# A change to a kernel

A Trainium2 kernel in raw Bass. Each change is traced through the code before it is run; then its result is given, and at the end why.

## The inputs

From the reference program:

~~~python
kernel_name = 'mk_adaln_d1_jaxref_r8_2fb08e'
~~~

The reference program's inputs, by name, type and shape:

~~~text
L0_attn_x: float32 [8, 1024, 128]
L0_attn_enc_q: float32 [8, 128, 16]
L0_attn_enc_v: float32 [8, 128, 16]
L0_attn_metric_w1: float32 [128, 64]
L0_attn_metric_b1: float32 [64]
L0_attn_metric_w2: float32 [64, 128]
L0_attn_metric_b2: float32 [128]
L0_attn_base_metric: float32 [8, 16]
L0_attn_hebb_U: float32 [8, 16, 4]
L0_attn_hebb_V: float32 [8, 4, 16]
L0_attn_decoder: float32 [128, 128]
L0_ffn_Wr: float32 [8, 128]
L0_ffn_A: float32 [8, 64, 128]
L0_ffn_Bw: float32 [8, 128, 64]
L0_c: float32 [8, 128]
L0_wmod: float32 [128, 768]
~~~

## The kernel

This version passes the check below. Parts that the changes do not touch are left out, as marked.

~~~python
from contextlib import ExitStack
import numpy as np
import concourse.bass as bass
from concourse import mybir
ALU = mybir.AluOpType
ACT = mybir.ActivationFunctionType
F32 = mybir.dt.float32
BF16 = mybir.dt.bfloat16
AX_X = mybir.AxisListType.X
P = 128
NB, T, D = 8, 1024, 128
NH, HD = 8, 16
WIN, TOPK = 64, 32
RANK = 4
NE, ER = 8, 64
NR, NG = 4, 2
TP = T + WIN
CH = P
NCH = NB * T // CH
CPB = T // CH
HALF = 512
VD = HD + 1
HW = WIN // 2
QH0 = WIN
QW = 2 * HD
B0 = WIN + QW
PW = B0 + WIN
SW = 3 * B0
NBLK = T // WIN + 1
VP = 2 * VD
NT = 17
BIG = 1e30
GONE = -3e38
KEEP = -16.0
EPS_LN = 1e-5
GATE2 = 0.2 * 0.2
C_ID = 0
C_MASK = C_ID + P
C_OWN = C_MASK + PW
C_ROW = C_OWN + 2 * CH
C_SELN = C_ROW + 3
C_SELQ = C_SELN + NG * NH
C_SELE = C_SELQ + NR * HD
C_BLK = C_SELE + HD
C_EXP = C_BLK + NG * NR
C_END = C_EXP + NE * ER
# ... lines 47 to 52 left out
    before = np.where(j > i, 0.0, BIG)
# ... lines 54 to 74 left out
def counting():
    jp, j = np.arange(WIN)[:, None], np.arange(WIN)[None, :]
    eye, after = (jp == j).astype(np.float32), (jp >= j).astype(np.float32)
    below, equal = 97.0 * eye - 1.0, 33.0 * eye - after
    m = np.zeros((P, 2, P), np.float32)
    for a in range(2):
        rows = slice(a * WIN, (a + 1) * WIN)
        m[rows, 0, rows] = 0.5 * (equal - below)
        m[rows, 1, rows] = -0.5 * equal
    return m
def adaln_block(nc, x, encq, encv, w1, b1, w2, b2, base, hebu, hebv, dec, wr, amat, bmat, cin, wmod, consts, counts, out):
    ctx = ExitStack()
    def sb(name, shape, dt=F32):
        return ctx.enter_context(nc.sbuf_tensor(name, shape, dt))
    def sem(name):
        return ctx.enter_context(nc.semaphore(name))
    with ctx:
# ... lines 92 to 115 left out
        bias = sb("bias", [P, 7])
# ... lines 117 to 134 left out
        key = sb("key", [P, 2, NH * WIN])
# ... lines 136 to 160 left out
        low_high = modn_all[:, 0:NH * WIN].rearrange("p (u h j) -> p u h j", u=2, h=NH)
        top = sb("top", [P, 2, NH, NT])
# ... lines 163 to 168 left out
        count_f = big[:, 1, 1, 0:2 * P]
        vst = sb("vst", [P, NBLK, 4, VP])
        qh = sb("qh", [P, 4, NH, 2 * HD])
        cst = sb("cst", [P, 2, NH, VD])
        den = sb("den", [P, 2, NH])
        rden = sb("rden", [P, 2, NH])
        n2 = sb("n2", [P, 4, NH])
        lnn = sb("lnn", [P, NH])
        rnn = sb("rnn", [P, 2, NH])
        gat = sb("gat", [P, 4, NH])
        hsc = sb("hsc", [P, NH])
        t1 = sb("t1", [P, NH * HD])
        t2 = sb("t2", [P, NH * HD])
        osp = sb("osp", [P, 2, NH * HD])
        oT = sb("oT", [P, 2, CH])
        xs = sb("xs", [P, 4, D])
        x2 = sb("x2", [P, 2, D])
# ... lines 186 to 193 left out
        psD = ctx.enter_context(nc.psum_tensor("psD", [P, 4, 512], F32))
        psW = ctx.enter_context(nc.psum_tensor("psW", [P, 2, 512], F32))
        psC = ctx.enter_context(nc.psum_tensor("psC", [P, 512], F32))
        psX = ctx.enter_context(nc.psum_tensor("psX", [P, 512], F32))
        pH = psD[:].rearrange("p r (g x) -> p (r g) x", g=NG)
        pA, pB = pH[:, :, 0:WIN], pH[:, :, B0:PW]
        pQH = pH[:, :, QH0:B0]
        pXT, pV = psW[:, 0], psW[:, 0]
        pDT, pZ = psW[:, 1], psW[:, 1]
        pHigh = psW[:, 1, 0:NH * NT]
        pC = psC[:, 0:8 * VP]
        pN = psW[0:2 * NH, 0, 3 * WIN:6 * WIN]
        pNN = psW[:, 0, 6 * WIN:6 * WIN + NH]
        pN2 = psX[:, 0:P]
# ... lines 208 to 267 left out
        n2_ready = sem("n2_ready")
        gat_ready = sem("gat_ready")
        lnn_done = sem("lnn_done")
        rnn_ready = sem("rnn_ready")
        rows_in = [sem("rows_in0"), sem("rows_in1")]
        dist_ready = sem("dist_ready")
        qhs_ready = sem("qhs_ready")
        outer_ready = sem("outer_ready")
        d2_ready = sem("d2_ready")
        pair_done = sem("pair_done")
        picked = sem("picked")
        top_set = sem("top_set")
        high_done = sem("high_done")
        theta_ready = sem("theta_ready")
        diff_ready = sem("diff_ready")
        dT_ready = sem("dT_ready")
# ... lines 284 to 289 left out
        w_ready = sem("w_ready")
        wab_ready = sem("wab_ready")
        v_ready = sem("v_ready")
        vst_ready = sem("vst_ready")
        c_ready = sem("c_ready")
        cst_ready = sem("cst_ready")
        den_done = sem("den_done")
        rden_ready = sem("rden_ready")
        mix_step = sem("mix_step")
        osp_ready = sem("osp_ready")
        po_ready = sem("po_ready")
        oT_ready = sem("oT_ready")
        att_ready = sem("att_ready")
        nm_done = sem("nm_done")
        rs_done = sem("rs_done")
# ... lines 305 to 315 left out
        def need(eng, s, value):
            if value > 0:
                eng.wait_ge(s, value)
        ROWS_IN = 16 * (NR + NG + NG)
        FIRST, LAST = -3, NCH + 3
        def steps(step, routing=None):
            for i in range(FIRST, LAST + 1):
                if routing and i <= 1:
                    routing(i)
                step(i)
        def there(k):
            return 0 <= k < NCH
        def column(k):
            return k * CH + (k // CPB) * WIN
        def new_blocks(k):
            c = k % CPB
            return [2 * c + n for n in range(3) if n or c == 0]
# ... lines 333 to 355 left out
            def step(i):
                k = i + 3
                if there(k):
                    s, c0 = k % 2, column(k)
                    need(sync, dist_ready, k - 1)
                    for r in range(NR):
                        rows = slice(32 * r, 32 * r + HD + 1)
                        sync.dma_start(tst[rows, s], qT_all[rows, :, c0 + WIN:c0 + WIN + CH]).then_inc(rows_in[s], 16)
                    sync.wait_ge(nst_ready, k + 1)
                    sync.wait_ge(s_ready, k + 1)
                    for g in range(NG):
                        sync.dma_start(sst[HD:P:32, s, g].rearrange("p (n x) -> p n x", n=3)[:, :, 0:WIN],
                                       nst[g:NH:NG, s].rearrange("p (n x) -> p n x", n=3)).then_inc(rows_in[s], 16)
                    for g in range(NG):
                        sync.dma_start(tst[HD + 1:P:32, s, g], nst[g:NH:NG, s, WIN:3 * WIN]).then_inc(rows_in[s], 16)
                k = i + 1
                if there(k):
                    need(sync, att_ready, k - 3)
                    sync.dma_start(xs[:, k % 4], xc[:, k]).then_inc(xs_in[k % 4], 16)
                k = i - 4
                if there(k):
                    sync.wait_ge(yo_ready, k + 1)
                    sync.dma_start(oc[:, k], yo[:, k % 2]).then_inc(out_in[k % 2], 16)
# ... lines 379 to 386 left out
        def _(pool):
            links = [0]
            def link(ins):
                links[0] += 1
                ins.then_inc(pool_chain, 1)
                pool.wait_ge(pool_chain, links[0])
# ... lines 393 to 405 left out
            nc.gpsimd.tensor_copy(windows[:, :, :, 0:HD], con[:, C_SELE:C_SELE + HD].unsqueeze(1).unsqueeze(1)
                                  .broadcast_to([P, 2 * NG, 2, HD])).then_inc(ones_set, 1)
            nc.gpsimd.tensor_copy(ident_bf[:], ident).then_inc(bf_set, 1)
            nc.gpsimd.tensor_copy(mask_bf[:], con[:, C_MASK:C_MASK + PW]).then_inc(bf_set, 1)
            pool.wait_ge(count_in, 16)
            nc.gpsimd.tensor_copy(count_bf[:].rearrange("p m j -> p (m j)"), count_f).then_inc(bf_set, 1)
            pool.wait_ge(wts_in, 16 * 13)
            pool.wait_ge(ones_set, 1)
# ... lines 414 to 419 left out
            for b in range(NB):
                c0 = b * TP
                pool.wait_ge(hT_ready, 2 * b + 1)
                nc.gpsimd.tensor_copy(hT_all[:, bass.ds(c0, WIN)],
                                      hT_all[:, bass.ds(c0 + WIN, 1)].broadcast_to([P, WIN])).then_inc(pads_ready, 1)
                pool.wait_ge(q_ready, 4 * b + 2)
                nc.gpsimd.tensor_copy(qT_all[:, :, bass.ds(c0, WIN)],
                                      qT_all[:, :, bass.ds(c0 + WIN, 1)].broadcast_to([P, NG, WIN])).then_inc(pads_ready, 1)
            pool.wait_ge(pads_ready, 2 * NB)
            pool.wait_ge(q_ready, 4 * NB)
# ... lines 430 to 433 left out
            nc.gpsimd.tensor_copy(selm[:, :, :, NH:2 * NH],
                                  seln.unsqueeze(1).broadcast_to([P, NB, NG, NH])).then_inc(selm_ready, 1)
            def step(i):
                k = i - 1
# ... lines 438 to 445 left out
                if there(k):
                    b, c0 = k // CPB, column(k)
                    win = qT_all[:, :, c0:c0 + 3 * WIN]
                    need(pool, pn_ready, k)
                    nc.gpsimd.tensor_tensor(sqs[:], win, win, ALU.mult).then_inc(opnd_ready, 1)
                    need(pool, dist_ready, k - 1)
                    nc.gpsimd.tensor_tensor(sst[:, k % 2].rearrange("p g (n x) -> p g n x", n=3)[:, :, :, 0:WIN],
# ... lines 453 to 456 left out
                if there(k):
                    pool.wait_ge(nm_done, k + 1)
                    pool.wait_ge(rs_done, k + 1)
                    need(pool, pn2_ready, k - 1)
                    nc.gpsimd.tensor_scalar(n_c[:, k % 2], x2[:, k % 2], nm_c[:, k % 2:k % 2 + 1], rs_c[:, k % 2:k % 2 + 1],
                                            ALU.add, ALU.mult).then_inc(nc_ready, 1)
                k = i + 1
                if there(k):
                    pool.wait_ge(n2_ready, k + 1)
                    need(pool, mix_step, 4 * (k - 4) + 1)
                    nc.gpsimd.tensor_scalar(gat[:, k % 4], n2[:, k % 4], GATE2, 0.1, ALU.is_gt, ALU.mult).then_inc(gat_ready, 1)
                k = i - 2
                if there(k):
                    s, s4 = k % 2, k % 4
                    q, hb = qh[:, s4, :, 0:HD], qh[:, s4, :, HD:2 * HD]
                    h3 = "p (h e) -> p h e"
                    pool.wait_ge(rnn_ready, k + 1)
                    pool.wait_ge(gat_ready, k + 1)
                    need(pool, mix_step, 4 * k)
                    nc.gpsimd.tensor_tensor(hsc[:], gat[:, s4], rnn[:, s], ALU.mult).then_inc(mix_step, 1)
                    pool.wait_ge(mix_step, 4 * k + 1)
                    nc.gpsimd.tensor_tensor(t2[:].rearrange(h3, h=NH), hb, hsc[:].unsqueeze(2).broadcast_to([P, NH, HD]),
                                            ALU.mult).then_inc(mix_step, 1)
                    pool.wait_ge(rden_ready, k + 1)
                    need(pool, osp_ready, k)
                    nc.gpsimd.tensor_tensor(t1[:].rearrange(h3, h=NH), cst[:, s, :, 0:HD],
                                            rden[:, s].unsqueeze(2).broadcast_to([P, NH, HD]), ALU.mult).then_inc(mix_step, 1)
                    pool.wait_ge(mix_step, 4 * k + 3)
                    nc.gpsimd.tensor_tensor(t1[:], t1[:], t2[:], ALU.add).then_inc(mix_step, 1)
                    need(pool, po_ready, k - 1)
                    pool.wait_ge(mix_step, 4 * k + 4)
                    nc.gpsimd.tensor_tensor(osp[:, s].rearrange(h3, h=NH), t1[:].rearrange(h3, h=NH), q,
                                            ALU.mult).then_inc(osp_ready, 1)
                k = i - 1
                if there(k):
                    pool.wait_ge(w_ready, k + 1)
                    need(pool, c_ready, k - 1)
                    for v, part in enumerate((of_own, of_before)):
                        nc.gpsimd.tensor_tensor(wab[:, k % 2, v].rearrange("p (r t) -> p r t", r=4),
                                                wsel.rearrange("p (r t) -> p r t", r=4),
                                                part.unsqueeze(1).broadcast_to([P, 4, CH]), ALU.mult).then_inc(wab_ready, 1)
            def routing(i):
                if i == 0:
                    pool.wait_ge(r0_dve, 10)
                    for kt in range(2, 4):
                        nc.gpsimd.tensor_tensor(bsc[:, kt], b_sb[:, kt].unsqueeze(1).broadcast_to([P, NB, D]),
                                                gate_er[:, kt].unsqueeze(2).broadcast_to([P, NB, D]), ALU.mult).then_inc(bsc_ready, 1)
                if i == 1:
                    pool.wait_ge(pG_ready, 2)
            steps(step, routing)
        @block.scalar
        def _(act):
            act.preload_act_table_set("natural_log_exp_and_others")
            act.wait_ge(c_in, 32)
            nc.scalar.activation(ec[:], c_sb[:], ACT.Exp, scale=-1.0).then_inc(ec_ready, 1)
            act.wait_ge(bias_set, 7)
            def logvar(n, u):
                act.wait_ge(mv_ready, 4 * n + 4)
                nc.scalar.activation(rs_p[:, u], mv_p[:, u, :, 1], ACT.Ln, bias=bias[:, 0:1]).then_inc(lnv_p, 1)
            def invstd(n, u):
                act.wait_ge(lnv_p, n + 1)
                nc.scalar.activation(rs_p[:, u], rs_p[:, u], ACT.Exp, scale=-0.5).then_inc(rs_ready, 1)
            for n in range(2):
                logvar(n, n)
                invstd(n, n)
            act.wait_ge(pmod_ready, 1)
            nc.scalar.activation(modT[:].rearrange("p j b -> p (j b)"), psC[:, 0:6 * NB], ACT.Copy).then_inc(modT_ready, 1)
            act.wait_ge(pmod_ready, 2)
            for j in range(2):
                nc.scalar.activation(modn[:, j * 384:(j + 1) * 384], psW[0:NB, j, 0:384], ACT.Copy).then_inc(modn_ready, 1)
            act.wait_ge(modT_ready, 2)
            act.wait_ge(con_in, 16)
            def columns(n):
                return bass.ds((n // 2) * TP + WIN + (n % 2) * HALF, HALF)
            def to_hT(n, u):
                b = n // 2
                act.wait_ge(pT_ready, n + 1)
                nc.scalar.activation(hT_all[:, columns(n)], psW[:, u % 2], ACT.Identity, bias=modT[:, 0, bass.ds(b, 1)],
                                     scale=modT[:, 1, bass.ds(b, 1)]).then_inc(hT_ready, 1)
            def to_q(n, u):
                for g in range(NG):
                    act.wait_ge(pq_ready, 2 * n + g + 1)
                    nc.scalar.activation(qT_all[:, g, columns(n)], psD[:, 2 * (u % 2) + g], ACT.Relu,
                                         bias=con[:, C_ROW + 2:C_ROW + 3],
                                         accum_out=qsum[:, g, u % 2, bass.ds(n // 2, 1)]).then_inc(q_ready, 1)
            to_hT(0, 0)
            act.wait_ge(pheb_ready, 2)
            for g in range(NG):
                nc.scalar.activation(selheb[:, g, 1], psX[:, 256 + g * 64:320 + g * 64], ACT.Copy).then_inc(selheb_ready, 1)
            for s in range(2):
                windows = sst[:, s].rearrange("p g (n x) -> p g n x", n=3)[:, :, 0:2, QH0:B0]
                heb = psX[:, 384:384 + NG * HD].rearrange("p (g e) -> p g e", g=NG)
                nc.scalar.activation(windows[:, :, :, HD:QW], heb.unsqueeze(2).broadcast_to([P, NG, 2, HD]),
                                     ACT.Copy).then_inc(selheb_ready, 1)
            logvar(2, 2)
            invstd(2, 2)
# ... lines 553 to 566 left out
            act.wait_ge(pm1_ready, 1)
            nc.scalar.activation(h1[:], psX[0:64, 0:NB], ACT.Gelu, bias=b1_sb[:]).then_inc(h1_ready, 1)
            act.wait_ge(p0_ready, 1)
            nc.scalar.activation(z8[:, 0:2].rearrange("p a b -> p (a b)"), psW[0:NB, 1, 0:256], ACT.Copy).then_inc(r0_act, 1)
            nc.scalar.activation(z8[:, 2], psW[0:NB, 1, 256:384], ACT.Relu).then_inc(r0_act, 1)
            act.preload_act_table_set("natural_log_exp_and_others")
            act.wait_ge(z_ready, 1)
            nc.scalar.activation(sp[:, 1], sp[:, 0], ACT.Abs).then_inc(sp_act, 1)
            act.wait_ge(sp_act, 1)
            nc.scalar.activation(sp[:, 2], sp[:, 1], ACT.Exp, scale=-1.0).then_inc(sp_act, 1)
            act.wait_ge(r0_dve, 1)
            nc.scalar.activation(s8[:, 2], s8[:, 1], ACT.Ln).then_inc(r0_act, 1)
            act.wait_ge(r0_act, 3)
            nc.scalar.activation(s8[:, 3], s8[:, 2], ACT.Exp, scale=-0.5).then_inc(r0_act, 1)
            act.wait_ge(sp_dve, 1)
            nc.scalar.activation(sp[:, 4], sp[:, 3], ACT.Ln).then_inc(sp_act, 1)
            def routing(i):
                if i == -2:
                    act.wait_ge(r0_dve, 4)
                    nc.scalar.activation(s8[:, 7, 0:1], s8[:, 6, 1:2], ACT.Ln, bias=bias[0:NB, 0:1]).then_inc(r0_act, 1)
                    act.wait_ge(r0_act, 5)
                    nc.scalar.activation(s8[:, 7, 1:2], s8[:, 7, 0:1], ACT.Exp, scale=-0.5).then_inc(r0_act, 1)
                    act.wait_ge(r0_dve, 7)
                    nc.scalar.activation(s8[:, 11], s8[:, 8], ACT.Exp, bias=s8[:, 10, 0:1]).then_inc(r0_act, 1)
            def step(i):
                k = i - 4
                if there(k):
                    s = k % 2
                    act.wait_ge(mvc_ready, k + 1)
                    need(act, nc_ready, k - 1)
                    need(act, rs_done, k)
                    nc.scalar.activation(lv_c[:], mv_c[:, s, 1:2], ACT.Ln, bias=bias[:, 0:1]).then_inc(lnc_done, 1)
                    nc.scalar.activation(nm_c[:, s:s + 1], mv_c[:, s, 0:1], ACT.Copy, scale=-1.0).then_inc(nm_done, 1)
                    act.wait_ge(lnc_done, k + 1)
                    nc.scalar.activation(rs_c[:, s:s + 1], lv_c[:], ACT.Exp, scale=-0.5).then_inc(rs_done, 1)
                k = i - 1
                if there(k):
                    act.wait_ge(n2_ready, k + 1)
                    need(act, mix_step, 4 * (k - 2) + 1)
                    need(act, rnn_ready, k)
                    nc.scalar.activation(lnn[:], n2[:, k % 4], ACT.Ln, bias=bias[:, 6:7]).then_inc(lnn_done, 1)
                    act.wait_ge(lnn_done, k + 1)
                    nc.scalar.activation(rnn[:, k % 2], lnn[:], ACT.Exp, scale=-0.5).then_inc(rnn_ready, 1)
                k = i + 1
                if there(k):
                    act.wait_ge(dist_ready, k + 1)
                    need(act, osp_ready, k - 3)
                    nc.scalar.activation(qh[:, k % 4], pQH, ACT.Copy).then_inc(qhs_ready, 1)
                    need(act, diff_ready, k - 1)
                    need(act, xT_ready, k - 1)
                    nc.scalar.activation(key[:, k % 2].rearrange("p (h j) -> p h j", h=NH), pA, ACT.Relu).then_inc(outer_ready, 1)
                k = i - 2
                if there(k):
# ... lines 620 to 622 left out
                    for v in range(2):
                        rows = slice(v * WIN, (v + 1) * WIN)
                        nc.scalar.activation(cst[rows, k % 2].rearrange("p (r a) e -> p r (a e)", r=4), pc[rows, :, v],
                                             ACT.Copy).then_inc(cst_ready, 1)
                k = i - 1
                if there(k):
                    act.wait_ge(dT_ready, k + 1)
                    need(act, count_ready, k)
                    nc.scalar.activation(fst[:, 0], pDT, ACT.Sign, bias=bias[:, 4:5]).then_inc(f_ready, 1)
                    nc.scalar.activation(fst[:, 1], pDT, ACT.Sign, bias=bias[:, 5:6]).then_inc(f_ready, 1)
                need(act, pnn_ready, min(i + 3, NCH))
                need(act, pn_ready, min(i + 4, NCH))
# ... lines 635 to 646 left out
                if there(k):
                    s = k % 2
                    need(act, rows_in[s], ROWS_IN * (k // 2))
                    nc.scalar.activation(nst[:, s], pN, ACT.Copy).then_inc(nst_ready, 1)
                k = i + 2
                if there(k):
                    need(act, gat_ready, k - 3)
                    need(act, rnn_ready, k - 3)
                    nc.scalar.activation(n2[:, k % 4], pNN, ACT.Copy, scale=-2.0).then_inc(n2_ready, 1)
                k = i - 4
                if there(k):
                    b = k // CPB
                    act.wait_ge(pn2_ready, k + 1)
                    act.wait_ge(att_ready, min(k + 2, NCH))
                    need(act, y_ready, k - 1)
                    nc.scalar.activation(h2T[:, k % 2], pN2, ACT.Identity, bias=modT[:, 3, b:b + 1],
                                         scale=modT[:, 4, b:b + 1]).then_inc(h2T_ready, 1)
                k = i - 3
                if there(k):
                    act.wait_ge(att_ready, k + 1)
                    need(act, y_ready, k - 1)
                    nc.scalar.activation(x2[:, k % 2], pAtt, ACT.Copy).then_inc(x2_ready, 1)
                k = i + 1
                if there(k):
                    e = infl[:, k % 2]
                    if k == 0:
                        act.wait_ge(r0_pe, 3)
                    act.wait_ge(xT_ready, k + 1)
                    need(act, w_ready, k - 1)
                    nc.scalar.activation(e, pXT, ACT.Ln, bias=bias[:, 1:2]).then_inc(ln_done, 1)
                    act.wait_ge(ln_done, k + 1)
                    nc.scalar.activation(e, e, ACT.Exp, scale=0.5).then_inc(root_done, 1)
                k = i - 4
                if there(k):
                    act.wait_ge(y_ready, k + 1)
                    need(act, po_ready, min(k + 3, NCH))
                    need(act, out_in[k % 2], 16 * (k // 2))
                    nc.scalar.activation(yo[:, k % 2], pY, ACT.Copy).then_inc(yo_ready, 1)
                k = i - 2
                if there(k):
                    act.wait_ge(po_ready, k + 1)
                    need(act, att_ready, k - 1)
                    nc.scalar.activation(oT[:, k % 2], pO, ACT.Copy).then_inc(oT_ready, 1)
                k = i + 1
                if there(k):
                    e = infl[:, k % 2]
                    act.wait_ge(root_done, k + 1)
                    nc.scalar.activation(e, e, ACT.Exp, scale=-1.0).then_inc(infl_ready, 1)
            steps(step, routing)
        @block.vector
        def _(dve):
            links = [0]
            def link(ins):
                links[0] += 1
                ins.then_inc(dve_chain, 1)
                dve.wait_ge(dve_chain, links[0])
            v = nc.vector
            def stats(n, u):
                dve.wait_ge(xp_in[u], 16 * (n // 4) + 16)
                for c in range(4):
                    v.bn_stats(st_p[:, u, c], xp[:, u, c]).then_inc(st_ready, 1)
                for c in range(4):
                    dve.wait_ge(st_ready, 4 * n + c + 1)
                    v.bn_aggr(mv_p[:, u, c], st_p[:, u, c]).then_inc(mv_ready, 1)
            def normalise(n, u):
                dve.wait_ge(rs_ready, n + 1)
                need(dve, pT_ready, n - 1)
                for c in range(4):
                    last = v.tensor_scalar(xn[:, u % 2, c], xp[:, u, c], mv_p[:, u, c, 0:1],
                                           rs_p[:, u, c:c + 1], ALU.subtract, ALU.mult)
                last.then_inc(xn_ready, 1)
            def every_8th(b):
                dve.wait_ge(q_ready, 4 * b + 4)
                v.tensor_reduce(qsum8[:, :, bass.ds(b, 1)], qT_all[:, :, bass.ds(b * TP + WIN, T // 8, step=8)],
                                AX_X, ALU.add).then_inc(qsum8_ready, 1)
            stats(0, 0)
            dve.wait_ge(ec_ready, 1)
# ... lines 724 to 767 left out
            def gate_weights(pr):
                dve.wait_ge(pgate_ready, pr + 1)
                two = slice(2 * pr, 2 * pr + 2)
                gate_ps = psC[:].rearrange("p (b u d) -> p b u d", b=2, u=2)
                v.tensor_tensor(dec_b[:, two], dec_sb[:].unsqueeze(1).broadcast_to([P, 2, D]), gate_ps[:, :, 0], ALU.mult)
                v.tensor_copy(g_b[:, two], gate_ps[:, :, 1]).then_inc(gatew_ready, 1)
# ... lines 774 to 826 left out
            def routing(i):
                if i == -1:
# ... lines 829 to 831 left out
                    link(v.max(s8[:, 9], lg))
                    v.tensor_scalar(s8[:, 10, 0:1], s8[:, 9, 0:1], -1.0, None, ALU.mult).then_inc(r0_dve, 1)
                    link(v.tensor_scalar(s8[:, 12], lg, s8[:, 9, 1:2], None, ALU.is_gt))
                    link(v.tensor_scalar(s8[:, 13], lg, s8[:, 9, 1:2], None, ALU.is_equal))
# ... lines 836 to 847 left out
                    link(v.reciprocal(s8[:, 19, 1:2], s8[:, 19, 0:1]))
                    v.tensor_scalar(s8[:, 20], s8[:, 18], s8[:, 19, 1:2], None, ALU.mult).then_inc(r0_dve, 1)
                    dve.wait_ge(r0_pe, 5)
                    v.tensor_copy(gateT[:], psX[0:NE, 152:152 + NB]).then_inc(r0_dve, 1)
                    dve.wait_ge(r0_pe, 6)
                    v.tensor_copy(gate_er[:].rearrange("p k b -> p (k b)"), psX[:, 160:160 + 4 * NB]).then_inc(r0_dve, 1)
                if i == 0:
                    dve.wait_ge(r0_dve, 10)
                    for kt in range(2):
                        v.tensor_tensor(bsc[:, kt], b_sb[:, kt].unsqueeze(1).broadcast_to([P, NB, D]),
                                        gate_er[:, kt].unsqueeze(2).broadcast_to([P, NB, D]), ALU.mult).then_inc(bsc_ready, 1)
                if i == 1:
                    expert_matrices(0)
            def expert_matrices(half):
                four = slice(4 * half, 4 * half + 4)
                dve.wait_ge(pG_ready, half + 1)
                need(dve, gb_ready, half)
                link(v.tensor_tensor(mI[:], (psC, psX)[half][:].rearrange("p (b d) -> p b d", b=4),
                                     ident.unsqueeze(1).broadcast_to([P, 4, D]), ALU.add))
                v.tensor_tensor(g_b[:, four], g_b[:, four], mI[:], ALU.mult).then_inc(gb_ready, 1)
            def pick(rnd, u):
                where = slice(8 * rnd + 1, 8 * rnd + 9)
                for h in range(NH):
                    last = v.max(top[:, u, h, where], low_high[:, u, h])
                last.then_inc(picked, 1)
            def drop(u):
                for h in range(NH):
                    last = v.match_replace(low_high[:, u, h], top[:, u, h, 1:9], low_high[:, u, h], GONE)
                last.then_inc(picked, 1)
            def step(i):
                if there(i):
                    x4 = key[:, i % 2].rearrange("p (h u j) -> p h j u", h=NH, u=2)
                    dve.wait_ge(d2_ready, i + 1)
                    need(dve, theta_ready, i)
                    v.tensor_reduce(low_high[:, 0], x4, AX_X, ALU.min).then_inc(pair_done, 1)
                    v.tensor_reduce(low_high[:, 1], x4, AX_X, ALU.max, negate=True).then_inc(pair_done, 1)
                    dve.wait_ge(pair_done, 2 * i + 1)
                    pick(0, 0)
                    dve.wait_ge(pair_done, 2 * i + 2)
                    pick(0, 1)
                    dve.wait_ge(picked, 6 * i + 1)
                    drop(0)
                    if i == 1:
                        expert_matrices(1)
                k = i - 2
                if there(k):
                    s = k % 2
                    dve.wait_ge(cst_ready, 2 * k + 2)
                    need(dve, rden_ready, k - 1)
                    v.tensor_scalar(den[:, s], cst[:, s, :, HD], 1e-8, None, ALU.add).then_inc(den_done, 1)
                k = i + 1
                if there(k):
                    dve.wait_ge(outer_ready, k + 1)
                    e = key[:, k % 2].rearrange("p (h j) -> p h j", h=NH)
                    v.scalar_tensor_tensor(out=e, in0=pB, scalar=0.0, in1=e, op0=ALU.max, op1=ALU.min).then_inc(d2_ready, 1)
                k = i - 2
                if there(k):
                    dve.wait_ge(den_done, k + 1)
                    v.reciprocal(rden[:, k % 2], den[:, k % 2]).then_inc(rden_ready, 1)
                if there(i):
                    dve.wait_ge(picked, 6 * i + 2)
                    drop(1)
                k = i - 1
                if there(k):
# ... lines 912 to 914 left out
                    v.scalar_tensor_tensor(out=wsel, in0=pZ, scalar=KEEP, in1=infl[:, k % 2], op0=ALU.is_ge,
                                           op1=ALU.mult).then_inc(w_ready, 1)
                if there(i):
                    dve.wait_ge(picked, 6 * i + 3)
                    pick(1, 0)
                k = i - 3
# ... lines 921 to 924 left out
                if there(i):
                    dve.wait_ge(picked, 6 * i + 4)
                    pick(1, 1)
                if there(k):
                    dve.wait_ge(stc_ready, k + 1)
                    need(dve, nc_ready, k - 1)
                    v.bn_aggr(mv_c[:, k % 2], st_c[:]).then_inc(mvc_ready, 1)
                if there(i):
                    dve.wait_ge(picked, 6 * i + 6)
                    need(dve, w_ready, i)
                    if i == 0:
                        dve.wait_ge(top_set, 2)
                    v.tensor_scalar(pHigh, top[:, 1].rearrange("p h n -> p (h n)"), -1.0, None, ALU.mult).then_inc(high_done, 1)
                    dve.wait_ge(high_done, i + 1)
                    need(dve, diff_ready, i - 1)
                    v.tensor_tensor_scan(meet[:, i % 2].rearrange("p h n -> p (h n)"), pHigh,
                                         top[:, 0].rearrange("p h n -> p (h n)"), BIG, ALU.min, ALU.max).then_inc(theta_ready, 1)
            steps(step, routing)
        @block.tensor
        def _(pe):
# ... lines 945 to 955 left out
            def to_pT(n, u):
                pe.wait_ge(xn_ready, n + 1)
                need(pe, hT_ready, n - 1)
                for c in range(4):
                    last = nc.tensor.transpose(psW[:, u % 2, c * P:(c + 1) * P], xn[:, u % 2, c], ident)
                last.then_inc(pT_ready, 1)
            def to_pq(n, u):
                pe.wait_ge(hT_ready, n + 1)
                for g in range(NG):
                    mm(psD[:, 2 * (u % 2) + g], encq_sb[:, g],
                       hT_all[:, bass.ds((n // 2) * TP + WIN + (n % 2) * HALF, HALF)],
                       start=True, stop=True).then_inc(pq_ready, 1)
            to_pT(0, 0)
            to_pT(1, 1)
            pe.wait_ge(diag_ready, 2 * NG)
            for g in range(NG):
                mm(psX[:, 384 + g * HD:384 + (g + 1) * HD], udiag[:, g].rearrange("k r e -> k (r e)"), hebv_sb[:],
                   start=True, stop=True)
                mm(psX[:, 256 + g * 64:320 + g * 64], udiag[:, g].rearrange("k r e -> k (r e)"),
                   vdiag[:, g].rearrange("k r e -> k (r e)"), start=True, stop=True).then_inc(pheb_ready, 1)
            to_pq(0, 0)
            for n0 in range(1, 2 * NB - 4, 4):
# ... lines 978 to 984 left out
            def gate_rows(pr):
                pe.wait_ge(gates_n_ready, 1)
                need(pe, gatew_ready, pr)
                for j in range(2):
                    last = mm(psC[:, j * 256:(j + 1) * 256], con[0:NB, 2 * pr + j:2 * pr + j + 1].broadcast_to([NB, P]),
                              gn[:].rearrange("b u d -> b (u d)"), start=True, stop=True)
                last.then_inc(pgate_ready, 1)
# ... lines 992 to 1013 left out
            def routing(i):
                if i == -2:
                    pe.wait_ge(z_ready, 1)
                    pe.wait_ge(r0_dve, 2)
                    nc.tensor.transpose(psX[:, 128:128 + NB], z8[:, 6], con[0:NB, 0:NB]).then_inc(r0_pe, 1)
                    pe.wait_ge(r0_dve, 3)
                    mm(psX[0:NB, 256:384], o0T[:], dec_sb[:], start=True, stop=True).then_inc(r0_pe, 1)
                    gate_rows(3)
                    pe.wait_ge(r0_dve, 5)
                    nc.tensor.transpose(psX[:, 136:136 + NB], z8[:, 8], con[0:NB, 0:NB]).then_inc(r0_pe, 1)
                    pe.wait_ge(r0_dve, 6)
                    mm(psX[0:NB, 144:144 + NE], h0T[:], wr_sb[:], start=True, stop=True).then_inc(r0_pe, 1)
                if i == -1:
                    pe.wait_ge(r0_dve, 8)
                    nc.tensor.transpose(psX[0:NE, 152:152 + NB], s8[:, 20], con[0:NB, 0:NB]).then_inc(r0_pe, 1)
                    pe.wait_ge(r0_dve, 9)
                    for kt in range(4):
# ... lines 1031 to 1042 left out
            def bank_of(r):
                return psD[:, r].rearrange("p (g x) -> p g x", g=NG)
            def masks(r):
                mm(bank_of(r)[:, :, 0:PW], ident_bf[:], mask_bf[:].unsqueeze(1).broadcast_to([P, NG, PW]), start=True,
                   stop=False, skip_group_check=True)
            def distances(s):
                for g in range(NG):
                    for r in range(NR):
                        strip = slice(32 * r, 32 * r + HD + 2)
                        for late in range(2):
                            toks = slice(late * WIN, (late + 1) * WIN)
                            last = mm(bank_of(r)[toks, g, 0:PW], tst[strip, s, g, toks], sst[strip, s, g, late * B0:late * B0 + PW],
                                      start=False, stop=(g == NG - 1), skip_group_check=True)
                return last
            def keep_clock(bank, width, times):
                for _ in range(times):
                    mm(bank[0:1, 0:NG * width].rearrange("p (g x) -> p g x", g=NG), ident_bf[:, 0:1],
                       mask_bf[:, 0:width].unsqueeze(1).broadcast_to([P, NG, width]), start=True, stop=True)
            def step(i):
                k = i - 2
                if there(k):
                    blk = 2 * (k % CPB)
                    if k == 0:
                        pe.wait_ge(gb_ready, 2)
                    pe.wait_ge(vst_ready, 2 * k + 2)
                    need(pe, cst_ready, 2 * k)
                    keep_clock(psC, PW, 3)
                    pe.wait_ge(wab_ready, 2 * k + 2)
                    for r in range(4):
                        cols = slice(r * P, (r + 1) * P)
                        o = pC[:, r * 2 * VP:(r + 1) * 2 * VP].rearrange("p (v x) -> p v x", v=2)
                        mm(o, wab[:, k % 2, 0, cols], vst[:, blk + 1:blk + 3, r], start=True, stop=False)
                        last = mm(o, wab[:, k % 2, 1, cols], vst[:, blk:blk + 2, r], start=False, stop=True)
# ... lines 1076 to 1098 left out
                    last.then_inc(pn_ready, 1)
                k = i + 2
                if there(k):
                    pe.wait_ge(nst_ready, k + 1)
                    mm(pNN, nst[:, k % 2, WIN:3 * WIN], con[0:2 * NH, C_ID + NH:C_ID + 2 * NH], start=True,
                       stop=True).then_inc(pnn_ready, 1)
                k = i - 1
                if there(k):
                    pe.wait_ge(f_ready, 2 * k + 2)
                    mm(pZ, count_bf[:, 0], fst[:, 0], start=True, stop=False)
                    mm(pZ, count_bf[:, 1], fst[:, 1], start=False, stop=True).then_inc(count_ready, 1)
                k = i - 4
                if there(k):
                    pe.wait_ge(nc_ready, k + 1)
                    need(pe, oT_ready, min(k + 2, NCH))
                    need(pe, yo_ready, k)
                    nc.tensor.transpose(pN2, n_c[:, k % 2], ident).then_inc(pn2_ready, 1)
                k = i - 3
                if there(k):
                    pe.wait_ge(xs_in[k % 4], 16 * (k // 4) + 16)
                    pe.wait_ge(oT_ready, k + 1)
                    need(pe, yo_ready, k - 1)
                    mm(pAtt, ident, xs[:, k % 4], start=True, stop=False)
                    mm(pAtt, oT[:, k % 2], dec_b[:, k // CPB], start=False, stop=True).then_inc(att_ready, 1)
                k = i + 2
                if there(k):
                    pe.wait_ge(rows_in[k % 2], ROWS_IN * (k // 2) + ROWS_IN)
                    need(pe, d2_ready, k)
                    for r in range(NR):
                        masks(r)
                    distances(k % 2).then_inc(dist_ready, 1)
                k = i + 1
                if there(k):
                    pe.wait_ge(d2_ready, k + 1)
                    need(pe, vst_ready, 2 * (k - 1))
                    pe.wait_ge(nst_ready, min(k + 3, NCH))
                    pe.wait_ge(n2_ready, min(k + 2, NCH))
                    for r in range(4):
                        last = nc.tensor.transpose(pXT[:, r * P:(r + 1) * P], key[:, k % 2, r * P:(r + 1) * P], ident)
                    last.then_inc(xT_ready, 1)
                k = i - 4
                if there(k):
                    pe.wait_ge(h2T_ready, k + 1)
                    need(pe, x2_ready, min(k + 2, NCH))
                    mm(pY, ident, x2[:, k % 2], start=True, stop=False)
                    mm(pY, h2T[:, k % 2], g_b[:, k // CPB], start=False, stop=True).then_inc(y_ready, 1)
                k = i - 2
                if there(k):
                    need(pe, x2_ready, k)
                    need(pe, h2T_ready, k - 1)
                    keep_clock(psX[:, 2 * P:4 * P], P, 3)
                    pe.wait_ge(osp_ready, k + 1)
                    nc.tensor.transpose(pO, osp[:, k % 2], ident).then_inc(po_ready, 1)
            steps(step, routing)
def kernel(**inputs):
    import concourse.bacc as bacc
    from concourse.bass_utils import run_bass_kernel_spmd
    a = {k.replace("L0_", ""): np.asarray(v) for k, v in inputs.items()}
    def padded(w):
        w = w.reshape(w.shape[:-1] + (NR, NG, HD))
        w = np.moveaxis(w, -2, -3)
        w = np.pad(w, [(0, 0)] * (w.ndim - 1) + [(0, 32 - HD)])
        return w.reshape(w.shape[:-3] + (NG, P))
# ... lines 1162 to 1184 left out
    args = [nc.dram_tensor(k, v.shape, F32, kind="ExternalInput").ap() for k, v in arrays.items()]
    args.append(nc.dram_tensor("out_0", (NB * T, D), F32, kind="ExternalOutput").ap())
# ... lines 1187 to 1190 left out
~~~

## The check

Each version is built for the chip and then run in the instruction-level simulator with its race detector on. The run must end, and the outputs must be finite and agree with the reference within bounds. A version can fail by a data race, a semaphore race, a deadlock, NaN or inf, wrong values, a read of memory that it has not written, or a refusal by the build. The simulator fills memory that was never written with NaN and refuses most reads of bytes that still belong to an earlier tile. The race detector takes semaphore waits and drains, with what follows from them, as order. Queue order serves between TensorE's matmuls and transposes, except in the row-tile case below; on another engine it does not order a compute instruction's write after an earlier compute instruction's read, whatever the distance. It also counts as data races, when nothing orders them, two engines on one PSUM bank and 32-partition quadrant, reads included; two matmuls from different row tiles of one tiling mode into one bank and quadrant; and two Pool instructions in which different Q7 cores both read or both write the same 16 partitions, the cores being counted from each operand's start partition. A wait on an engine's compute instruction covers its earlier compute instructions. Most reads of SBUF or PSUM bytes last written under another tensor's name are refused, padding included.

## Change 1, to the kernel above

~~~diff
--- before.py
+++ after.py
@@ -172,11 +172,11 @@
         cst = sb("cst", [P, 2, NH, VD])
         den = sb("den", [P, 2, NH])
         rden = sb("rden", [P, 2, NH])
-        n2 = sb("n2", [P, 4, NH])
-        lnn = sb("lnn", [P, NH])
-        rnn = sb("rnn", [P, 2, NH])
-        gat = sb("gat", [P, 4, NH])
-        hsc = sb("hsc", [P, NH])
+        n2 = sb("n2", [P, 2, 4 * NH])
+        lnn = sb("lnn", [P, 4 * NH])
+        rnn = sb("rnn", [P, 4 * NH])
+        gat = sb("gat", [P, 4 * NH])
+        hsc = sb("hsc", [P, 4 * NH])
         t1 = sb("t1", [P, NH * HD])
         t2 = sb("t2", [P, NH * HD])
         osp = sb("osp", [P, 2, NH * HD])
@@ -198,6 +198,7 @@
         pH = psD[:].rearrange("p r (g x) -> p (r g) x", g=NG)
         pA, pB = pH[:, :, 0:WIN], pH[:, :, B0:PW]
         pQH = pH[:, :, QH0:B0]
+        pHi = pH[:, :, PW:PW + HW]
         pXT, pV = psW[:, 0], psW[:, 0]
         pDT, pZ = psW[:, 1], psW[:, 1]
         pHigh = psW[:, 1, 0:NH * NT]
@@ -274,6 +275,7 @@
         qhs_ready = sem("qhs_ready")
         outer_ready = sem("outer_ready")
         d2_ready = sem("d2_ready")
+        hi_ready = sem("hi_ready")
         pair_done = sem("pair_done")
         picked = sem("picked")
         top_set = sem("top_set")
@@ -295,6 +297,7 @@
         cst_ready = sem("cst_ready")
         den_done = sem("den_done")
         rden_ready = sem("rden_ready")
+        hsc_ready = sem("hsc_ready")
         mix_step = sem("mix_step")
         osp_ready = sem("osp_ready")
         po_ready = sem("po_ready")
@@ -460,31 +463,32 @@
                     need(pool, pn2_ready, k - 1)
                     nc.gpsimd.tensor_scalar(n_c[:, k % 2], x2[:, k % 2], nm_c[:, k % 2:k % 2 + 1], rs_c[:, k % 2:k % 2 + 1],
                                             ALU.add, ALU.mult).then_inc(nc_ready, 1)
-                k = i + 1
-                if there(k):
-                    pool.wait_ge(n2_ready, k + 1)
-                    need(pool, mix_step, 4 * (k - 4) + 1)
-                    nc.gpsimd.tensor_scalar(gat[:, k % 4], n2[:, k % 4], GATE2, 0.1, ALU.is_gt, ALU.mult).then_inc(gat_ready, 1)
+                if there(i - 2) and i % 4 == 2:
+                    four = (i - 2) // 4
+                    pool.wait_ge(n2_ready, 4 * four + 4)
+                    need(pool, hsc_ready, four)
+                    nc.gpsimd.tensor_scalar(gat[:], n2[:, four % 2], GATE2, 0.1, ALU.is_gt, ALU.mult).then_inc(gat_ready, 1)
+                    pool.wait_ge(gat_ready, four + 1)
+                    pool.wait_ge(rnn_ready, four + 1)
+                    need(pool, mix_step, 3 * (i - 2))
+                    nc.gpsimd.tensor_tensor(hsc[:], gat[:], rnn[:], ALU.mult).then_inc(hsc_ready, 1)
                 k = i - 2
                 if there(k):
                     s, s4 = k % 2, k % 4
                     q, hb = qh[:, s4, :, 0:HD], qh[:, s4, :, HD:2 * HD]
                     h3 = "p (h e) -> p h e"
-                    pool.wait_ge(rnn_ready, k + 1)
-                    pool.wait_ge(gat_ready, k + 1)
-                    need(pool, mix_step, 4 * k)
-                    nc.gpsimd.tensor_tensor(hsc[:], gat[:, s4], rnn[:, s], ALU.mult).then_inc(mix_step, 1)
-                    pool.wait_ge(mix_step, 4 * k + 1)
-                    nc.gpsimd.tensor_tensor(t2[:].rearrange(h3, h=NH), hb, hsc[:].unsqueeze(2).broadcast_to([P, NH, HD]),
-                                            ALU.mult).then_inc(mix_step, 1)
+                    pool.wait_ge(hsc_ready, k // 4 + 1)
+                    need(pool, mix_step, 3 * k)
+                    nc.gpsimd.tensor_tensor(t2[:].rearrange(h3, h=NH), hb, hsc[:, k % 4 * NH:(k % 4 + 1) * NH].unsqueeze(2)
+                                            .broadcast_to([P, NH, HD]), ALU.mult).then_inc(mix_step, 1)
                     pool.wait_ge(rden_ready, k + 1)
                     need(pool, osp_ready, k)
                     nc.gpsimd.tensor_tensor(t1[:].rearrange(h3, h=NH), cst[:, s, :, 0:HD],
                                             rden[:, s].unsqueeze(2).broadcast_to([P, NH, HD]), ALU.mult).then_inc(mix_step, 1)
-                    pool.wait_ge(mix_step, 4 * k + 3)
+                    pool.wait_ge(mix_step, 3 * k + 2)
                     nc.gpsimd.tensor_tensor(t1[:], t1[:], t2[:], ALU.add).then_inc(mix_step, 1)
                     need(pool, po_ready, k - 1)
-                    pool.wait_ge(mix_step, 4 * k + 4)
+                    pool.wait_ge(mix_step, 3 * k + 3)
                     nc.gpsimd.tensor_tensor(osp[:, s].rearrange(h3, h=NH), t1[:].rearrange(h3, h=NH), q,
                                             ALU.mult).then_inc(osp_ready, 1)
                 k = i - 1
@@ -599,17 +603,18 @@
                     nc.scalar.activation(nm_c[:, s:s + 1], mv_c[:, s, 0:1], ACT.Copy, scale=-1.0).then_inc(nm_done, 1)
                     act.wait_ge(lnc_done, k + 1)
                     nc.scalar.activation(rs_c[:, s:s + 1], lv_c[:], ACT.Exp, scale=-0.5).then_inc(rs_done, 1)
-                k = i - 1
-                if there(k):
-                    act.wait_ge(n2_ready, k + 1)
-                    need(act, mix_step, 4 * (k - 2) + 1)
-                    need(act, rnn_ready, k)
-                    nc.scalar.activation(lnn[:], n2[:, k % 4], ACT.Ln, bias=bias[:, 6:7]).then_inc(lnn_done, 1)
-                    act.wait_ge(lnn_done, k + 1)
-                    nc.scalar.activation(rnn[:, k % 2], lnn[:], ACT.Exp, scale=-0.5).then_inc(rnn_ready, 1)
+                if there(i - 2) and i % 4 == 2:
+                    four = (i - 2) // 4
+                    act.wait_ge(n2_ready, 4 * four + 4)
+                    need(act, rnn_ready, four)
+                    nc.scalar.activation(lnn[:], n2[:, four % 2], ACT.Ln, bias=bias[:, 6:7]).then_inc(lnn_done, 1)
+                    act.wait_ge(lnn_done, four + 1)
+                    need(act, hsc_ready, four)
+                    nc.scalar.activation(rnn[:], lnn[:], ACT.Exp, scale=-0.5).then_inc(rnn_ready, 1)
                 k = i + 1
                 if there(k):
                     act.wait_ge(dist_ready, k + 1)
+                    need(act, pair_done, 2 * k)
                     need(act, osp_ready, k - 3)
                     nc.scalar.activation(qh[:, k % 4], pQH, ACT.Copy).then_inc(qhs_ready, 1)
                     need(act, diff_ready, k - 1)
@@ -650,9 +655,10 @@
                     nc.scalar.activation(nst[:, s], pN, ACT.Copy).then_inc(nst_ready, 1)
                 k = i + 2
                 if there(k):
-                    need(act, gat_ready, k - 3)
-                    need(act, rnn_ready, k - 3)
-                    nc.scalar.activation(n2[:, k % 4], pNN, ACT.Copy, scale=-2.0).then_inc(n2_ready, 1)
+                    need(act, gat_ready, k // 4 - 1)
+                    need(act, rnn_ready, k // 4 - 1)
+                    nc.scalar.activation(n2[:, k // 4 % 2, k % 4 * NH:(k % 4 + 1) * NH], pNN, ACT.Copy,
+                                         scale=-2.0).then_inc(n2_ready, 1)
                 k = i - 4
                 if there(k):
                     b = k // CPB
@@ -668,6 +674,11 @@
                     nc.scalar.activation(x2[:, k % 2], pAtt, ACT.Copy).then_inc(x2_ready, 1)
                 k = i + 1
                 if there(k):
+                    act.wait_ge(d2_ready, k + 1)
+                    act.wait_ge(dist_ready, min(k + 2, NCH))
+                    need(act, pair_done, 2 * k)
+                    high = key[:, k % 2].rearrange("p (h u j) -> p h u j", h=NH, u=2)[:, :, 1]
+                    nc.scalar.activation(pHi, high, ACT.Copy, scale=-1.0).then_inc(hi_ready, 1)
                     e = infl[:, k % 2]
                     if k == 0:
                         act.wait_ge(r0_pe, 3)
@@ -676,6 +687,13 @@
                     nc.scalar.activation(e, pXT, ACT.Ln, bias=bias[:, 1:2]).then_inc(ln_done, 1)
                     act.wait_ge(ln_done, k + 1)
                     nc.scalar.activation(e, e, ACT.Exp, scale=0.5).then_inc(root_done, 1)
+                if there(i):
+                    act.wait_ge(picked, 6 * i + 6)
+                    need(act, w_ready, i)
+                    if i == 0:
+                        act.wait_ge(top_set, 2)
+                    nc.scalar.activation(pHigh, top[:, 1].rearrange("p h n -> p (h n)"), ACT.Copy,
+                                         scale=-1.0).then_inc(high_done, 1)
                 k = i - 4
                 if there(k):
                     act.wait_ge(y_ready, k + 1)
@@ -874,14 +892,19 @@
                 for h in range(NH):
                     last = v.match_replace(low_high[:, u, h], top[:, u, h, 1:9], low_high[:, u, h], GONE)
                 last.then_inc(picked, 1)
+            def pairs(k):
+                lo = key[:, k % 2].rearrange("p (h u j) -> p h u j", h=NH, u=2)[:, :, 0]
+                dve.wait_ge(hi_ready, k + 1)
+                need(dve, picked, 6 * k - 1)
+                v.scalar_tensor_tensor(out=low_high[:, 0], in0=pHi, scalar=-1.0, in1=lo, op0=ALU.mult,
+                                       op1=ALU.min).then_inc(pair_done, 1)
+                need(dve, picked, 6 * k)
+                v.scalar_tensor_tensor(out=low_high[:, 1], in0=lo, scalar=-1.0, in1=pHi, op0=ALU.mult,
+                                       op1=ALU.min).then_inc(pair_done, 1)
             def step(i):
                 if there(i):
-                    x4 = key[:, i % 2].rearrange("p (h u j) -> p h j u", h=NH, u=2)
-                    dve.wait_ge(d2_ready, i + 1)
+                    dve.wait_ge(pair_done, 2 * i + 1)
                     need(dve, theta_ready, i)
-                    v.tensor_reduce(low_high[:, 0], x4, AX_X, ALU.min).then_inc(pair_done, 1)
-                    v.tensor_reduce(low_high[:, 1], x4, AX_X, ALU.max, negate=True).then_inc(pair_done, 1)
-                    dve.wait_ge(pair_done, 2 * i + 1)
                     pick(0, 0)
                     dve.wait_ge(pair_done, 2 * i + 2)
                     pick(0, 1)
@@ -929,12 +952,9 @@
                     dve.wait_ge(stc_ready, k + 1)
                     need(dve, nc_ready, k - 1)
                     v.bn_aggr(mv_c[:, k % 2], st_c[:]).then_inc(mvc_ready, 1)
+                if there(i + 1):
+                    pairs(i + 1)
                 if there(i):
-                    dve.wait_ge(picked, 6 * i + 6)
-                    need(dve, w_ready, i)
-                    if i == 0:
-                        dve.wait_ge(top_set, 2)
-                    v.tensor_scalar(pHigh, top[:, 1].rearrange("p h n -> p (h n)"), -1.0, None, ALU.mult).then_inc(high_done, 1)
                     dve.wait_ge(high_done, i + 1)
                     need(dve, diff_ready, i - 1)
                     v.tensor_tensor_scan(meet[:, i % 2].rearrange("p h n -> p (h n)"), pHigh,
@@ -1058,6 +1078,10 @@
                 for _ in range(times):
                     mm(bank[0:1, 0:NG * width].rearrange("p (g x) -> p g x", g=NG), ident_bf[:, 0:1],
                        mask_bf[:, 0:width].unsqueeze(1).broadcast_to([P, NG, width]), start=True, stop=True)
+            def drained(i, times):
+                if times:
+                    need(pe, d2_ready, min(i + 2, NCH))
+                    keep_clock(psD[:, 0], PW, times)
             def step(i):
                 k = i - 2
                 if there(k):
@@ -1066,7 +1090,7 @@
                         pe.wait_ge(gb_ready, 2)
                     pe.wait_ge(vst_ready, 2 * k + 2)
                     need(pe, cst_ready, 2 * k)
-                    keep_clock(psC, PW, 3)
+                    keep_clock(psC, PW, {NCH: 0, NCH + 1: 9}.get(i, 3))
                     pe.wait_ge(wab_ready, 2 * k + 2)
                     for r in range(4):
                         cols = slice(r * P, (r + 1) * P)
@@ -1102,11 +1126,14 @@
                     pe.wait_ge(nst_ready, k + 1)
                     mm(pNN, nst[:, k % 2, WIN:3 * WIN], con[0:2 * NH, C_ID + NH:C_ID + 2 * NH], start=True,
                        stop=True).then_inc(pnn_ready, 1)
+                if i >= NCH - 3:
+                    drained(i, {NCH - 3: 3, NCH - 2: 3, NCH - 1: 3, NCH: 3}.get(i, 0))
                 k = i - 1
                 if there(k):
                     pe.wait_ge(f_ready, 2 * k + 2)
                     mm(pZ, count_bf[:, 0], fst[:, 0], start=True, stop=False)
                     mm(pZ, count_bf[:, 1], fst[:, 1], start=False, stop=True).then_inc(count_ready, 1)
+                drained(i, {NCH + 2: 2, NCH + 3: 6}.get(i, 0))
                 k = i - 4
                 if there(k):
                     pe.wait_ge(nc_ready, k + 1)
@@ -1127,6 +1154,7 @@
                     for r in range(NR):
                         masks(r)
                     distances(k % 2).then_inc(dist_ready, 1)
+                drained(i, {NCH - 2: 5, NCH - 1: 5, NCH: 2, NCH + 2: 3, NCH + 3: 2}.get(i, 0))
                 k = i + 1
                 if there(k):
                     pe.wait_ge(d2_ready, k + 1)
@@ -1146,7 +1174,7 @@
                 if there(k):
                     need(pe, x2_ready, k)
                     need(pe, h2T_ready, k - 1)
-                    keep_clock(psX[:, 2 * P:4 * P], P, 3)
+                    keep_clock(psX[:, 2 * P:4 * P], P, {NCH: 2, NCH + 1: 7}.get(i, 2))
                     pe.wait_ge(osp_ready, k + 1)
                     nc.tensor.transpose(pO, osp[:, k % 2], ident).then_inc(po_ready, 1)
             steps(step, routing)
~~~

### Trace

1. The hunks, in order.
 - n2 becomes [P,2,4*NH], and lnn, rnn, gat and hsc become [P,4*NH].
 - New view pHi on psD, columns PW:PW+HW of each half bank; new semaphores hi_ready and hsc_ready.
 - Pool: gat and hsc run once per four chunks; mix_step goes from four to three per chunk.
 - ACT: Ln/Exp for rnn run once per four; qh gains a pair_done wait; n2 slots change.
 - ACT: writes pHi (hi_ready) and pHigh (high_done).
 - DVE: pairs(k) replaces two tensor_reduce and runs one step earlier; the pHigh write is removed.
 - PE: drained() adds keep_clock on psD bank 0 in the last steps; other keep_clock counts change.

2. Geometry. WIN=64, QW=32, so B0=96, PW=160, HW=32. pHi is columns 160:192 of each 256-column half, so [P,8,32] over the four psD banks; masks and distances write 0:160 only. NCH=64 and steps run from -3 to 67.

3. Do the batch boundaries of n2 fit? ACT writes n2 for k at step k-2, so chunks 0..3 are there after step 1; the Ln at step 2 waits `n2_ready, 4 * four + 4` = 4. The last batch is i=62, four=15, needing 64; chunk 63 was written at step 61. Overwriting slot 0 at k=8 needs gat_ready 1 and rnn_ready 1, after both readers of batch 0. This closes.

4. hsc, gat, rnn are single. At i=6 Pool rewrites hsc after `need(pool, mix_step, 3 * (i - 2))` = 12, which covers t2 of chunk 3 (value 10). gat waits hsc_ready 1, and rnn's Exp waits hsc_ready 1 on ACT. Pool step 2 needs rnn_ready 1 from ACT step 2, which needs no Pool work of that step. There is no cycle.

5. mix_step: t2 gives 3k+1, t1 gives 3k+2, the add gives 3k+3. The add waits 3k+2 and osp waits 3k+3; t2 of the next chunk waits 3(k+1). The count agrees.

6. The removed wait `rnn_ready, k + 1` also ordered qh(k), written by ACT at step k-1, before Pool's t2. For k=3 the new rnn Exp (ACT step 2) comes before qh(3) in that step. Is qh(3) unordered? Pool step 4 ends with `pool.wait_ge(w_ready, k + 1)` = 4; DVE waited `outer_ready` 4 in step 2, and ACT's Relu follows qh(3). t2 of chunk 3 is in Pool step 5, so it is ordered.

7. Values of pairs: pHi = -high; low is min(-pHi, lo), the second is min(-lo, -high) = -max. Each instruction has one PSUM input, as the Trainium skill's PSUM page requires for VectorE. ACT writes fp32 into PSUM, which is legal. The results match the old reduces.

8. Steady-state bank order in psD, chunk k. ACT's pHi(k) waits d2_ready k+1, dist_ready k+2 and pair_done 2k, so distances(k+1) has landed. DVE reads after hi_ready k+1. ACT reads pQH(k+1) only after `pair_done, 2 * k` with its own k, meaning pairs(k) are done. PE's distances(k+2) need d2_ready k+2, and d2(k+1) follows pairs(k) on DVE. It is ordered on a middle trip.

9. pHigh on ACT, psW bank 1: it waits picked 6i+6 and w_ready i, so pZ(i-1) has been read; DVE's scan waits high_done i+1. top_set is inherited through that wait. pairs(i+1) needs hi_ready, which ACT issues before pHigh in the step, so no cycle shows. pairs(0) now writes low_high, an alias of modn_all, one step earlier; the readers of modn_all are in part in left-out lines, and no guess is made.

10. drained: `mm(bank[0:1, 0:NG * width]...)` with psD[:, 0], width 160, writes columns 0:320 of bank 0, partition 0. That covers pHi columns 160:192 of half 0 and shares bank and quadrant with all of pHi's rows 0..31. So each call must be ordered against pHi writes and reads. Its only wait is `d2_ready, min(i + 2, NCH)`.

11. Step 61, first call: d2_ready 63. pairs(61) ran in DVE step 60, before d2(62); pHi(62) waits dist_ready 64, issued later in PE step 61. Closed.

12. Step 62, first call (three matmuls): d2_ready 64. ACT's pHi(63) is in ACT step 62. Before it, ACT waits `pn2_ready, k + 1` = 59 (k=58) and att_ready 60, which PE increments in step 62 after this call. So these three matmuls come first. Closed.

13. Step 62, call after the distances block: {NCH-2: 5}, five matmuls. They stand after pAtt of k=59, so att_ready 60 does not cover them. After `y_ready` 57 and 58, which PE had raised by its step 61, ACT's next waits before `nc.scalar.activation(pHi, high, ...)` are `d2_ready` 64, `dist_ready` 64 and `pair_done` 126. None follows the five matmuls. The next PE increment, xT_ready 64, is awaited only after the pHi write.

14. Could pHi(63) be ordered before them instead? PE's waits ahead of them in step 62 include oT_ready 60 and yo_ready 58 (both ACT step 61) and d2_ready 64, all before pHi(63). Left-out PE lines of that step precede pn2_ready 59, which pHi(63) itself follows, so they cannot supply it. Neither order holds.

15. So ACT's write and the TensorE writes touch bank 0, partitions 0..31, and the same bytes on partition 0, with no order. The Trainium skill's PSUM page says that a TensorE write with a ScalarE access in one bank and quadrant raises a collision. The pairs(63) reads in DVE step 62 also have no wait against these five matmuls.

16. Later calls (steps 63 to 67) rest partly on left-out PE lines 1076-1098; the verdict does not need them.

17. Forecast: counts, slots and values elsewhere hold. The unordered pair of step 13 is fixed by the printed waits and does not depend on schedule, so the race detector should report a PSUM data race near chunk 63. Overwritten pHi values on partition 0 would be a consequence.

Verdict before the run: it fails with a data race (chance of passing: 6 in 100).

### Result

The version failed with a data race.

~~~text
PsumBankConflict: PSUM bank conflict (core 0): Activation WRITE(psD) and the earlier PE WRITE(psD) both use PSUM bank 0, partitions 0-31, and nothing orders them: the earlier instruction is PE instruction #3657 and engine Activation is only synchronized with PE instructions through #3652.
Prior Instruction I-18024 :  PE Matmult out=[dt.float32@psD_set:[[2048, 1], [1, 320]]] in=[dt.bfloat16@mask_bf_set:[[160, 128], [0, 2], [1, 160]], dt.bfloat16@ident_bf_set:[[128, 128], [1, 1]]] start_tensor_calc=True stop_tensor_calc=True tile_size=(128, 32) tile_position=(0, 0) 
Current Instruction I-6900 : ACT Activation wait:S[pair_done]>=126 out=[dt.float32@psD_set+160:[[2048, 128], [256, 8], [1, 32]]] in=[dt.float32@key_set+544:[[1024, 128], [64, 8], [1, 32]], 0, -1, 0] func=ActivationFunctionType.Copy  update:S[hi_ready]++1
~~~

## Trying a fix

Step 13 found it: `pair_done` 126 marks pHi(63), and PE #3653 to #3657 are the five unordered matmuls. Before them PE must await pairs(63), `pair_done` 128, which covers later calls too. Inside `drained` that count would deadlock the first calls of steps 61 and 62.

~~~diff
--- before.py
+++ after.py
@@ -1155,4 +1155,6 @@
                         masks(r)
                     distances(k % 2).then_inc(dist_ready, 1)
+                if i == NCH - 2:
+                    pe.wait_ge(pair_done, 2 * NCH)
                 drained(i, {NCH - 2: 5, NCH - 1: 5, NCH: 2, NCH + 2: 3, NCH + 3: 2}.get(i, 0))
                 k = i + 1
~~~

`pair_done` 128 follows both DVE reads of pHi(63), hence its ACT write, so every later PE write to psD is ordered after them. pHi(63) needs `pn2_ready` 59 and `att_ready` 60, both issued ahead of the new wait, and pairs(63) does not need `xT_ready` 64, so no cycle shows. Left-out waits and a second fault in the tail, which the first run may have hidden, remain the risk. Chance of passing: 87 in 100.

The patched version passed the check.

The run confirms that waiting for `pair_done` 128 ends the reported race and that no deadlock follows; the patched version was not run on a chip. The patch cures the fault and keeps all fillers. It gives up overlap: the five matmuls, and chunk 63's `pXT` transposes behind them, now wait for pairs(63). Moving the five to step 62's first call would mend this pair, but leave step 63's calls without a printed wait on those reads.

## Why change 1 failed

The rule is the checker's: two engines on one PSUM bank and 32-partition quadrant need an order. Before the change `d2_ready` sufficed: ACT only read psD, the DVE's d2 was the last access to each chunk's distances, and PE's masks and distances waited for it. pHi adds an ACT write and two DVE reads after d2.

By the Trainium skill's PSUM page, a chip overlapping the two writes raises PSUM_COLLISION and mostly drops ACT's write; a late matmul would also overwrite columns 160:192 of partition 0.

The trace in hindsight. The forecast was right, and step 13 decided it. Step 15's second race, the `pairs(63)` reads against the same five matmuls, was not reported; the patched version orders those reads first. Steps 9 and 16 set left-out lines aside. The pass settles for the simulator step 9's earlier write by `pairs(0)`. The later drained calls, left open in step 16, stand behind the new wait in the patched version and pass.

To carry over. When filler matmuls are added to a PSUM bank that ScalarE and VectorE use, check each call for a wait that covers the last access by those engines to that bank and quadrant, or for a wait on the other side covering the fillers: a semaphore of an earlier read, such as `d2_ready` here, does not cover a later write.
